# Last tile reworked: its rows are mixed before the projection instead of after, with a new PSUM operand and a new output tail

A Trainium2 kernel in raw Bass, reviewed for correctness before it was run.

## The reference

~~~python
import numpy as np
import jax
import jax.numpy as jnp
def _softmax(x, axis=-1):
    return jax.nn.softmax(x, axis=axis)
def _gelu(x):
    return jax.nn.gelu(x, approximate=True)
def _silu(x):
    return jax.nn.silu(x)
def _sigmoid(x):
    return jax.nn.sigmoid(x)
def _layernorm(x, axis=-1, eps=1e-05):
    m = jnp.mean(x, axis=axis, keepdims=True)
    v = jnp.var(x, axis=axis, keepdims=True)
    return (x - m) / jnp.sqrt(v + eps)
def _scatter_add(tgt, idx, src, axis=0):
    return tgt.at[idx].add(src)
def _segment_sum(src, seg, n):
    return jax.ops.segment_sum(src, seg, n)
kernel_name = 'mk_cond_resid_d2_seqx_r8_648957'
def setup_inputs(seed: int=0):
    np.random.seed(seed)
    _w = jnp.asarray
    def _rec_inputs():
        import jax
        import jax.numpy as jnp
        _rk = jax.random.key(seed)
        x = -7.109e-05 + 0.9999 * jax.random.normal(jax.random.fold_in(_rk, 1), (64, 32, 512), jnp.float32)
        _lenS = 32 - jax.random.randint(jax.random.fold_in(_rk, 7), (64,), 0, max(1, 32 // 4) + 1, jnp.int32)
        _lenS2 = 32 - jax.random.randint(jax.random.fold_in(_rk, 8), (64,), 0, max(1, 32 // 4) + 1, jnp.int32)
        itok_B_0_15 = jax.random.randint(jax.random.fold_in(_rk, 11), (64,), 0, 16, jnp.int32)
        itok_B_0_23 = jax.random.randint(jax.random.fold_in(_rk, 12), (64,), 0, 24, jnp.int32)
        return (x, itok_B_0_15, itok_B_0_23)
    x, itok_B_0_15, itok_B_0_23 = _rec_inputs()
    def _L0_cond_setup():
        import jax, jax.numpy as jnp
        import numpy as np
        B, C, T = (64, 32, 512)
        S, D = (16, 32)
        key = jax.random.key(seed)
        k1, k2, k3 = jax.random.split(key, 3)
        x = jax.random.normal(k1, (B, C, T), dtype=jnp.float32)
        condition = jax.random.randint(k2, (B,), 0, S, dtype=jnp.int64)
        bound = float(np.sqrt(6.0 / C))
        weights = jax.random.uniform(k3, (S, C, D), dtype=jnp.float32, minval=-bound, maxval=bound)
        return {'x': x, 'condition': condition, 'weights': weights}
    _L0_cond_all = _L0_cond_setup()
    _L0_cond_in = {k: v for k, v in _L0_cond_all.items() if k in ('weights',)}
    del _L0_cond_all
    def _L1_cond_setup():
        import jax, jax.numpy as jnp
        import numpy as np
        R = 16
        ALPHA = 32
        SCALING = ALPHA / R
        SLOTS = 32
        IN_F = 512
        OUT_F = 512
        B, T = (8, 128)
        key = jax.random.key(seed)
        k1, k2, k3, k4, k5, k6 = jax.random.split(key, 6)
        x = jax.random.normal(k1, (B, T, IN_F), dtype=jnp.float32)
        adapter_mapping = jax.random.randint(k2, (B,), 0, SLOTS, dtype=jnp.int32)
        W = jax.random.normal(k3, (OUT_F, IN_F), dtype=jnp.float32) * 0.02
        b = jax.random.normal(k4, (OUT_F,), dtype=jnp.float32) * 0.02
        lora_As = jax.random.normal(k5, (SLOTS, IN_F, R), dtype=jnp.float32) * 0.02
        lora_Bs = jax.random.normal(k6, (SLOTS, R, OUT_F), dtype=jnp.float32) * 0.02
        return {'x': x, 'adapter_mapping': adapter_mapping, 'W': W, 'b': b, 'lora_As': lora_As, 'lora_Bs': lora_Bs}
    _L1_cond_all = _L1_cond_setup()
    _L1_cond_in = {k: v for k, v in _L1_cond_all.items() if k in ('W', 'b', 'lora_As', 'lora_Bs')}
    del _L1_cond_all
    return {'x': x, 'itok_B_0_15': itok_B_0_15, 'itok_B_0_23': itok_B_0_23, 'L0_cond_weights': _L0_cond_in['weights'], 'L1_cond_W': _L1_cond_in['W'], 'L1_cond_b': _L1_cond_in['b'], 'L1_cond_lora_As': _L1_cond_in['lora_As'], 'L1_cond_lora_Bs': _L1_cond_in['lora_Bs']}
def reference(x, itok_B_0_15, itok_B_0_23, L0_cond_weights, L1_cond_W, L1_cond_b, L1_cond_lora_As, L1_cond_lora_Bs):
    import jax
    import jax.numpy as jnp
    def _L0_cond_ref(x, condition, weights):
        import jax, jax.numpy as jnp
        import numpy as np
        B, C, T = (64, 32, 512)
        S, D = (16, 32)
        W = weights[condition]
        return jnp.einsum('bct,bcd->bdt', x, W)
    def _L1_cond_ref(x, adapter_mapping, W, b, lora_As, lora_Bs):
        import jax, jax.numpy as jnp
        import numpy as np
        R = 16
        ALPHA = 32
        SCALING = ALPHA / R
        SLOTS = 32
        IN_F = 512
        OUT_F = 512
        B, T = (8, 128)
        base_out = jnp.einsum('bti,oi->bto', x, W) + b
        A = lora_As[adapter_mapping]
        Bm = lora_Bs[adapter_mapping]
        lora_h = jnp.einsum('bti,bir->btr', x, A)
        lora_out = jnp.einsum('btr,bro->bto', lora_h, Bm)
        return base_out + lora_out * SCALING
    x = x + _L0_cond_ref(x, itok_B_0_15, L0_cond_weights)
    x = x + _L1_cond_ref(x, itok_B_0_23, L1_cond_W, L1_cond_b, L1_cond_lora_As, L1_cond_lora_Bs)
    return x
_drawn_inputs = setup_inputs
def setup_inputs(seed=0):
    import zlib
    import numpy as np
    out = dict(_drawn_inputs(seed))
    spreads = {}
    factors = {'L1_cond_b': 5.712}
    for name, (base, spread) in spreads.items():
        noise = np.random.default_rng([zlib.crc32(name.encode()), seed]).standard_normal(out[name].shape)
        drawn = base * np.exp(spread * noise) if base else spread * noise
        out[name] = jnp.asarray(drawn.astype(out[name].dtype))
    for name, factor in factors.items():
        out[name] = (out[name] * factor).astype(out[name].dtype)
    return out
~~~

## The kernel before

This version passed the check below.

~~~python
from contextlib import ExitStack
import concourse.bass as bass
from concourse import mybir
F32 = mybir.dt.float32
F32R = mybir.dt.float32r
BF16 = mybir.dt.bfloat16
I32 = mybir.dt.int32
U32 = mybir.dt.uint32
ALU = mybir.AluOpType
P = 128
ALPHA = 32
def lora_residual_program(nc, first, xt, ids_row, ids_of_p, w0, bias, lora_a, lora_b, out):
    _, _, KC, _ = xt.shape
    O = out.shape[2]
    TILES = xt.shape[0] + 2
    C, S0, _ = w0.shape
    SLOTS, _, _, R = lora_a.shape
    T = KC * P
    J = P // C
    JR = J * R
    B = TILES * J
    SCALING = float(ALPHA // R)
    WARM_UP = (512,) * 8 + (256,)
    NX = 3
    NA = 3
    NB = 3
    HALF = O // 2
    X0_AT = (0, 2 * P + O)
    W_AT = (2 * P, 4 * P + O, 4 * P + 2 * O, 4 * P + 3 * O)
    X1_AT = 4 * P + KC * O
    PIECES = (0, X0_AT[1], W_AT[2], W_AT[3], X1_AT, X1_AT + T)
    PIECE_OF_X1 = 4
    DIAGONAL_HALF = tuple(k * P // HALF for k in range(KC))
    HJ = J // 2
    AC = HJ * R
    NW = AC + HALF
    WROW = AC + HALF + 2 * AC
    A_AT = (0, AC + HALF)
    MOV = (0, AC)
    H_PS = (0, HALF)
    Z_PS = (AC, 0)
    LAST = TILES - 1
    PARTS = (slice(0, HALF), slice(HALF, HALF + P), slice(HALF + P, O))
    assert C == 32 and 2 * R == 32 and J == 4 and O == T == 512 and TILES % 2 == 0
    out_rows = out.rearrange("b c t -> (b c) t")
    with ExitStack() as ctx:
        def sb(name, shape, dt):
            return ctx.enter_context(nc.sbuf_tensor(name, shape, dt))
        def sem(name):
            return ctx.enter_context(nc.semaphore(name))
        ident = sb("ident", [P, P], F32)
        own_mask = sb("own_mask", [P, P], F32)
        own_mask0 = sb("own_mask0", [JR, J, C], F32)
        zeros = sb("zeros", [P, P], BF16)
        scratch = sb("scratch", [P, 1], F32)
        ids_sb = sb("ids_sb", [1, 2 * B], I32)
        ids_p_sb = sb("ids_p_sb", [P, TILES + 1], I32)
        r_of_p = sb("r_of_p", [P, 1], F32)
        b_index = sb("b_index", [P, TILES], U32)
        b_index_slot = [sb(f"b_index_slot{s}", [P, 1], U32) for s in range(NB)]
        w0_raw = sb("w0_raw", [C, S0, C], F32)
        m_raw = [sb(f"m_raw{s}", [P, P], F32) for s in range(2)]
        m_hi = [sb(f"m_hi{s}", [P, P], F32R) for s in range(2)]
        m_lo = [sb(f"m_lo{s}", [P, P], F32R) for s in range(2)]
        first_sb = sb("first_sb", [P, PIECES[-1]], F32)
        wa = sb("wa", [P, KC, 2, 2, WROW], F32R)
        a_raw = [sb(f"a_raw{s}", [P, J, KC, R], F32) for s in range(NA)]
        a0_sb = sb("a0_sb", [P, KC, JR], F32)
        bias_sb = sb("bias_sb", [P, O], F32)
        b_raw = [sb(f"b_raw{s}", [P, O], F32) for s in range(NB)]
        b_hi = [sb(f"b_hi{s}", [P, O], F32R) for s in range(2)]
        b_lo = [sb(f"b_lo{s}", [P, O], F32R) for s in range(2)]
        x_raw = [sb(f"x_raw{n}", [P, KC, P], F32) for n in range(NX)]
        x_hi = [sb(f"x_hi{s}", [P, KC, P], F32R) for s in range(2)]
        x_lo = [sb(f"x_lo{s}", [P, KC, P], F32R) for s in range(2)]
        h_split = [sb(f"h_split{s}", [P, J, 2, R], F32R) for s in range(2)]
        ht_sb = [sb(f"ht_sb{s}", [P, P], F32R) for s in range(2)]
        ht0_sb = sb("ht0_sb", [JR, P], F32)
        z_hi = [sb(f"z_hi{s}", [P, O], F32R) for s in range(2)]
        z_lo = [sb(f"z_lo{s}", [P, O], F32R) for s in range(2)]
        z_sb = sb("z_sb", [P, HALF], F32)
        y_sb = [sb(f"y_sb{s}", [P, O], F32) for s in range(2)]
        z_ps = [ctx.enter_context(nc.psum_tensor(f"z_ps{s}", [P, 2, 512], F32)) for s in range(2)]
        y_ps = [ctx.enter_context(nc.psum_tensor(f"y_ps{s}", [P, 512], F32)) for s in range(2)]
        y_last = ctx.enter_context(nc.psum_tensor("y_last", [P, 512], F32))
        ht_ps = ctx.enter_context(nc.psum_tensor("ht_ps", [P, 512], F32))
        ids_loaded = sem("ids_loaded")
        ids_p_loaded = sem("ids_p_loaded")
        w0_loaded = sem("w0_loaded")
        bias_loaded = sem("bias_loaded")
        first_loaded = [sem(f"first_loaded{n}") for n in range(len(PIECES) - 1)]
        x_loaded = [sem(f"x_loaded{n}") for n in range(NX)]
        a_loaded = [sem(f"a_loaded{s}") for s in range(NA)]
        a1_half_loaded = [sem(f"a1_half_loaded{half}") for half in range(2)]
        b_gathered = [sem(f"b_gathered{s}") for s in range(NB)]
        y_stored = [sem(f"y_stored{s}") for s in range(2)]
        last_part_stored = sem("last_part_stored")
        zeros_ready = sem("zeros_ready")
        ident_zero = sem("ident_zero")
        ident_ready = sem("ident_ready")
        mask_zero = sem("mask_zero")
        mask0_step = sem("mask0_step")
        mask_ready = sem("mask_ready")
        m_zero = sem("m_zero")
        r_ready = sem("r_ready")
        b_index_ready = sem("b_index_ready")
        b_index_copied = sem("b_index_copied")
        w0_plus_i = sem("w0_plus_i")
        m_raw_ready = sem("m_raw_ready")
        m_hi_ready = sem("m_hi_ready")
        w_plus_i = sem("w_plus_i")
        w_hi_ready = sem("w_hi_ready")
        w_ready = sem("w_ready")
        x_hi_ready = sem("x_hi_ready")
        x_ready = sem("x_ready")
        a_hi_ready = sem("a_hi_ready")
        a_ready = sem("a_ready")
        a0_ready = sem("a0_ready")
        b_hi_ready = sem("b_hi_ready")
        b_ready = sem("b_ready")
        m_ready = sem("m_ready")
        main_done = sem("main_done")
        h_hi_ready = sem("h_hi_ready")
        h_ready = sem("h_ready")
        ht_computed = sem("ht_computed")
        ht_ready = sem("ht_ready")
        lora_done = sem("lora_done")
        z_hi_ready = sem("z_hi_ready")
        z_ready = sem("z_ready")
        z_copied = sem("z_copied")
        y_computed = sem("y_computed")
        y_ready = sem("y_ready")
        block = ctx.enter_context(nc.Block())
        def cols(half):
            return slice(half * HALF, (half + 1) * HALF)
        def x_of(u):
            if u == 1:
                return first_sb[:, X1_AT:X1_AT + T].rearrange("p (k r) -> p k r", k=KC)
            return x_raw[(u - 2) % NX][:, :, :]
        def chunks(half):
            return slice(half * KC // 2, (half + 1) * KC // 2)
        def x0_chunk(k):
            at = X0_AT[k // 2] + k % 2 * P
            return first_sb[:, at:at + P]
        def w_raw(k):
            return first_sb[:, W_AT[k]:W_AT[k] + O]
        def a_half(u, half):
            return a_raw[u % NA][:, half * HJ:(half + 1) * HJ, :, :].rearrange("p j k r -> p k j r")
        def a_place(u, half, lo):
            row, at = (0, A_AT[1] + half * AC) if u == LAST else (half, A_AT[u % 2])
            return wa[:, :, lo, row, at:at + AC].rearrange("p k (j r) -> p k j r", j=HJ)
        def h_of(u):
            if u == LAST:
                return z_ps[1][:, 0, HALF:HALF + 2 * AC].rearrange("p (a j r) -> p a j r", a=2, j=HJ)
            at = H_PS[u % 2]
            return z_ps[u % 2][:, :, at:at + AC].rearrange("p a (j r) -> p a j r", j=HJ)
        def h_part(u, e):
            return h_split[u % 2][:, :, e, :].rearrange("p (a j) r -> p a j r", a=2)
        def z_of(u, half):
            return z_ps[u % 2][:, half, Z_PS[u % 2]:Z_PS[u % 2] + HALF]
        def y_part(n):
            return (y_ps[LAST % 2][:, 0:HALF], y_last[:, 0:P], ht_ps[:, 0:P])[n]
        def w_place(k, lo):
            return wa[:, k, lo, :, AC:AC + HALF]
        def w_whole(k):
            return w_raw(k).rearrange("p (a o) -> p a o", a=2)
        @block.sync
        def _(sp):
            adapters = [sp.alloc_register(f"adapter{j}") for j in range(J)]
            def load_first(n):
                at = slice(PIECES[n], PIECES[n + 1])
                sp.dma_start(first_sb[:, at], first[:, at]).then_inc(first_loaded[n], 16)
            def load_x(u):
                if u >= 2 + NX:
                    sp.wait_ge(x_ready, u - NX + 1)
                sp.dma_start(x_raw[(u - 2) % NX][:, :, :], xt[u - 2]).then_inc(x_loaded[(u - 2) % NX], 16)
            def load_a(u):
                if u == NA:
                    sp.wait_ge(a0_ready, 1)
                elif u > NA:
                    sp.wait_ge(a_ready, 2 * (u - NA))
                sp.load(adapters, ids_sb[0:1, u * J:(u + 1) * J])
                for j in range(J):
                    slot = sp.snap(adapters[j], min_val=0, max_val=SLOTS - 1)
                    sp.dma_start(a_raw[u % NA][:, j:j + 1, :, :].rearrange("p j k r -> p j (k r)"),
                                 lora_a[bass.ds(slot, 1)].rearrange("s p k r -> p s (k r)")
                                 ).then_inc(a1_half_loaded[j // HJ] if u == 1 else a_loaded[u % NA], 16)
            def store_y(u):
                sp.wait_ge(y_ready, u + 1)
                sp.dma_start(out_rows[u * P:(u + 1) * P, :], y_sb[u % 2][:, :]).then_inc(y_stored[u % 2], 16)
            for n in range(len(PIECES) - 1):
                load_first(n)
            sp.wait_ge(ids_loaded, 16)
            load_a(1)
            load_x(2)
            sp.dma_start(w0_raw[:, :, :], w0).then_inc(w0_loaded, 16)
            load_a(2)
            load_x(3)
            for u in range(1, TILES):
                if u + 2 < TILES:
                    load_a(u + 2)
                if u == 1:
                    sp.dma_start(bias_sb[:, :], bias).then_inc(bias_loaded, 16)
                    load_x(4)
                if u + 4 < TILES:
                    load_x(u + 4)
                if u >= 2:
                    store_y(u - 2)
            store_y(LAST - 1)
            for n, at in enumerate(PARTS[:-1]):
                sp.wait_ge(y_ready, LAST + 1 + n)
                sp.dma_start(out_rows[LAST * P:(LAST + 1) * P, at],
                             y_sb[LAST % 2][:, at]).then_inc(y_stored[LAST % 2], 16)
            sp.wait_ge(y_stored[0], 16 * (TILES // 2))
            sp.wait_ge(y_stored[1], 16 * (TILES // 2 + 1))
            sp.wait_ge(last_part_stored, 16)
        @block.gpsimd
        def _(pool):
            pool.memset(ident[:, :], 0.0).then_inc(ident_zero, 1)
            for s in range(2):
                pool.memset(m_raw[s][:, :], 0.0).then_inc(m_zero, 1)
            pool.wait_ge(ident_zero, 1)
            pool.affine_select(out=ident[:, :], in_=ident[:, :], compare_op=ALU.not_equal, fill=1.0,
                               base=0, pattern=[[-1, P]], channel_multiplier=1).then_inc(ident_ready, 1)
            pool.memset(own_mask0[:, :, :], SCALING).then_inc(mask0_step, 1)
            pool.wait_ge(mask0_step, 1)
            pool.affine_select(out=own_mask0[:, :, :], in_=own_mask0[:, :, :], compare_op=ALU.is_ge, fill=0.0,
                               base=0, pattern=[[-R, J], [0, C]], channel_multiplier=1).then_inc(mask0_step, 1)
            pool.wait_ge(mask0_step, 2)
            pool.affine_select(out=own_mask0[:, :, :], in_=own_mask0[:, :, :], compare_op=ALU.is_ge, fill=0.0,
                               base=R - 1, pattern=[[R, J], [0, C]], channel_multiplier=-1).then_inc(mask0_step, 1)
            pool.wait_ge(b_index_ready, 1)
            def gather_b(u):
                s = u % NB
                if u >= NB:
                    pool.wait_ge(b_gathered[s], 16 * (u // NB))
                if u == NB:
                    pool.wait_ge(lora_done, 2)
                elif u > NB:
                    pool.wait_ge(b_ready, u - NB)
                rows = slice(0, JR if u == 0 else P)
                pool.tensor_copy(b_index_slot[s][:, :], b_index[:, u:u + 1]).then_inc(b_index_copied, 1)
                pool.wait_ge(b_index_copied, u + 1)
                pool.indirect_dma_start(
                    b_raw[s][rows, :], None, lora_b.rearrange("s r o -> (s r) o"),
                    bass.IndirectOffsetOnAxis(ap=b_index_slot[s][rows, 0:1], axis=0)).then_inc(b_gathered[s], 16)
            def split_m(u):
                s = u % 2
                pool.wait_ge(m_raw_ready, u + 1)
                if u >= 2:
                    pool.wait_ge(y_computed, u - 1)
                pool.tensor_copy(m_hi[s][:, :], m_raw[s][:, :]).then_inc(m_hi_ready, 1)
                pool.wait_ge(m_hi_ready, u + 1)
                pool.tensor_tensor(m_lo[s][:, :], m_raw[s][:, :], m_hi[s][:, :], ALU.subtract).then_inc(m_ready, 1)
            for u in range(NB):
                gather_b(u)
            for u in range(TILES):
                split_m(u)
                if u + NB < TILES:
                    gather_b(u + NB)
        @block.scalar
        def _(act):
            act.dma_start(ids_sb[:, :], ids_row).then_inc(ids_loaded, 16)
            act.dma_start(ids_p_sb[:, :], ids_of_p).then_inc(ids_p_loaded, 16)
            act.wait_ge(zeros_ready, 1)
            act.copy(scratch[:, :], zeros[:, 0:1])
            adapters0 = [act.alloc_register(f"adapter0_{j}") for j in range(J)]
            act.wait_ge(ids_loaded, 16)
            act.load(adapters0, ids_sb[0:1, 0:J])
            for j in range(J):
                slot = act.snap(adapters0[j], min_val=0, max_val=SLOTS - 1)
                act.dma_start(a_raw[0][:, j:j + 1, :, :].rearrange("p j k r -> p j (k r)"),
                              lora_a[bass.ds(slot, 1)].rearrange("s p k r -> p s (k r)")
                              ).then_inc(a_loaded[0], 16)
            conds = [act.alloc_register(f"cond{j}") for j in range(J)]
            def build_m(u):
                s = u % 2
                if u >= 2:
                    act.wait_ge(m_ready, u - 1)
                act.load(conds, ids_sb[0:1, B + u * J:B + (u + 1) * J])
                slots = [act.snap(conds[j], min_val=0, max_val=S0 - 1) for j in range(J)]
                for j in range(J):
                    q = slice(j * C, (j + 1) * C)
                    last = act.copy(m_raw[s][q, q], w0_raw[:, bass.ds(slots[j], 1), :])
                last.then_inc(m_raw_ready, 1)
            def round_x1(half):
                if half == 0:
                    act.wait_ge(first_loaded[PIECE_OF_X1], 16)
                act.copy(x_hi[1][:, chunks(half), :], x_of(1)[:, chunks(half), :]).then_inc(x_hi_ready, 1)
            def round_x(u):
                act.wait_ge(x_loaded[(u - 2) % NX], 16 * ((u - 2) // NX + 1))
                if u >= 3:
                    act.wait_ge(main_done, u - 1)
                act.copy(x_hi[u % 2][:, :, :], x_of(u)).then_inc(x_hi_ready, 1)
            def round_w(k):
                act.wait_ge(w_plus_i, k + 1)
                act.copy(w_place(k, 0), w_whole(k)).then_inc(w_hi_ready, 1)
            def round_a(u):
                if u != 1:
                    act.wait_ge(a_loaded[u % NA], 16 * J * (u // NA + (u % NA != 1)))
                if u >= 3:
                    act.wait_ge(main_done, u - 1)
                for half in range(2):
                    if u == 1:
                        act.wait_ge(a1_half_loaded[half], 16 * HJ)
                    act.copy(a_place(u, half, 0), a_half(u, half)).then_inc(a_hi_ready, 1)
            def round_b(u):
                act.wait_ge(b_gathered[u % NB], 16 * (u // NB + 1))
                if u >= 3:
                    act.wait_ge(lora_done, 2 * (u - 1))
                act.copy(b_hi[u % 2][:, :], b_raw[u % NB][:, :]).then_inc(b_hi_ready, 1)
            def round_h(u):
                act.wait_ge(main_done, u + 1)
                if u >= 3:
                    act.wait_ge(ht_computed, u - 2)
                act.copy(h_part(u, 0), h_of(u)).then_inc(h_hi_ready, 1)
            def round_z(u, half):
                act.wait_ge(lora_done, 2 * u + half + 1)
                if u >= 2:
                    act.wait_ge(y_computed, u - 1)
                act.copy(z_hi[u % 2][:, cols(half)], z_of(u, half)).then_inc(z_hi_ready, 1)
            round_w(0)
            round_w(1)
            round_w(2)
            round_x1(0)
            act.wait_ge(a_loaded[0], 16 * J)
            act.copy(a0_sb[:, :, :].rearrange("p k (j r) -> p k j r", j=J),
                     a_raw[0][:, :, :, :].rearrange("p j k r -> p k j r")).then_inc(a0_ready, 1)
            round_x1(1)
            round_a(1)
            round_w(KC - 1)
            round_x(2)
            round_a(2)
            act.wait_ge(m_zero, 2)
            act.wait_ge(w0_plus_i, 1)
            build_m(0)
            round_z(0, 0)
            round_z(0, 1)
            round_b(1)
            for u in range(2, LAST):
                round_h(u - 1)
                round_x(u + 1)
                round_a(u + 1)
                build_m(u - 1)
                for half in range(2):
                    round_z(u - 1, half)
                round_b(u)
            round_h(LAST - 1)
            round_b(LAST)
            build_m(LAST - 1)
            for half in range(2):
                round_z(LAST - 1, half)
            round_h(LAST)
            build_m(LAST)
            round_z(LAST, 0)
            act.wait_ge(lora_done, 2 * LAST + 2)
            for n in range(2):
                act.copy(z_sb[:, n * P:(n + 1) * P], z_of(LAST, 1)[:, n * P:(n + 1) * P]).then_inc(z_copied, 1)
            act.wait_ge(y_ready, LAST + len(PARTS))
            act.dma_start(out_rows[LAST * P:(LAST + 1) * P, PARTS[-1]],
                          y_sb[LAST % 2][:, PARTS[-1]]).then_inc(last_part_stored, 16)
        @block.vector
        def _(dve):
            nc.vector.memset(zeros[:, :], 0.0).then_inc(zeros_ready, 1)
            nc.vector.memset(own_mask[:, :], 0.0).then_inc(mask_zero, 1)
            dve.wait_ge(mask_zero, 1)
            for j in range(J):
                q = slice(j * C, (j + 1) * C)
                last = nc.vector.memset(own_mask[q, q], SCALING)
            last.then_inc(mask_ready, 1)
            def rest_x1(half):
                dve.wait_ge(x_hi_ready, half + 1)
                nc.vector.tensor_tensor(x_lo[1][:, chunks(half), :], x_of(1)[:, chunks(half), :],
                                        x_hi[1][:, chunks(half), :], ALU.subtract).then_inc(x_ready, 1)
            def rest_x(u):
                dve.wait_ge(x_hi_ready, u + 1)
                nc.vector.tensor_tensor(x_lo[u % 2][:, :, :], x_of(u), x_hi[u % 2][:, :, :],
                                        ALU.subtract).then_inc(x_ready, 1)
            def add_identity(k):
                dve.wait_ge(first_loaded[k], 16)
                diagonal = w_raw(k)[:, k * P:(k + 1) * P]
                nc.vector.tensor_tensor(diagonal, diagonal, ident[:, :], ALU.add).then_inc(w_plus_i, 1)
            def rest_w(k):
                dve.wait_ge(w_hi_ready, k + 1)
                nc.vector.tensor_tensor(w_place(k, 1), w_whole(k), w_place(k, 0),
                                        ALU.subtract).then_inc(w_ready, 1)
            def rest_a(u):
                for half in range(2):
                    dve.wait_ge(a_hi_ready, 2 * (u - 1) + half + 1)
                    nc.vector.tensor_tensor(a_place(u, half, 1), a_half(u, half), a_place(u, half, 0),
                                            ALU.subtract).then_inc(a_ready, 1)
            def rest_b(u):
                dve.wait_ge(b_hi_ready, u)
                nc.vector.tensor_tensor(b_lo[u % 2][:, :], b_raw[u % NB][:, :], b_hi[u % 2][:, :],
                                        ALU.subtract).then_inc(b_ready, 1)
            def rest_h(u):
                dve.wait_ge(h_hi_ready, u)
                nc.vector.tensor_tensor(h_part(u, 1), h_of(u), h_part(u, 0), ALU.subtract).then_inc(h_ready, 1)
            def mask_ht(u):
                if u == 0:
                    dve.wait_ge(main_done, 1)
                    nc.vector.tensor_tensor(ht0_sb[:, :], ht_ps[0:JR, 0:P],
                                            own_mask0[:, :, :].rearrange("p j c -> p (j c)"),
                                            ALU.mult).then_inc(ht_ready, 1)
                    return
                dve.wait_ge(ht_computed, u)
                nc.vector.tensor_tensor(ht_sb[u % 2][:, :], ht_ps[:, 0:P], own_mask[:, :],
                                        ALU.mult).then_inc(ht_ready, 1)
            def rest_z(u, half):
                dve.wait_ge(z_hi_ready, 2 * u + half + 1)
                nc.vector.tensor_tensor(z_lo[u % 2][:, cols(half)], z_of(u, half), z_hi[u % 2][:, cols(half)],
                                        ALU.subtract).then_inc(z_ready, 1)
            def finish_y(u):
                dve.wait_ge(y_computed, u + 1)
                if u >= 2:
                    dve.wait_ge(y_stored[u % 2], 16 * (u // 2))
                nc.vector.tensor_tensor(y_sb[u % 2][:, :], y_ps[u % 2][:, :], bias_sb[:, :],
                                        ALU.add).then_inc(y_ready, 1)
            def index_b():
                dve.wait_ge(ids_p_loaded, 16)
                nc.vector.tensor_copy(r_of_p[:, :], ids_p_sb[:, TILES:TILES + 1]).then_inc(r_ready, 1)
                dve.wait_ge(r_ready, 1)
                nc.vector.tensor_scalar(b_index[:, :], ids_p_sb[:, 0:TILES], float(R), r_of_p[:, 0:1],
                                        ALU.mult, ALU.add).then_inc(b_index_ready, 1)
            dve.wait_ge(ident_ready, 1)
            add_identity(0)
            add_identity(1)
            index_b()
            rest_w(0)
            for k in range(1, KC - 1):
                add_identity(k + 1)
                rest_w(k)
            rest_x1(0)
            rest_x1(1)
            rest_a(1)
            rest_w(3)
            dve.wait_ge(mask0_step, 3)
            mask_ht(0)
            dve.wait_ge(w0_loaded, 16)
            nc.vector.tensor_tensor(w0_raw[:, :, :], w0_raw[:, :, :],
                                    ident[0:C, 0:C].rearrange("p (a d) -> p a d", a=1).broadcast_to([C, S0, C]),
                                    ALU.add).then_inc(w0_plus_i, 1)
            rest_x(2)
            rest_a(2)
            rest_z(0, 0)
            rest_z(0, 1)
            rest_b(1)
            dve.wait_ge(mask_ready, 1)
            for u in range(2, LAST):
                rest_h(u - 1)
                rest_x(u + 1)
                rest_a(u + 1)
                mask_ht(u - 1)
                if u == 2:
                    dve.wait_ge(bias_loaded, 16)
                finish_y(u - 2)
                for half in range(2):
                    rest_z(u - 1, half)
                rest_b(u)
            rest_h(LAST - 1)
            mask_ht(LAST - 1)
            rest_b(LAST)
            finish_y(LAST - 2)
            rest_z(LAST - 1, 0)
            rest_z(LAST - 1, 1)
            rest_h(LAST)
            mask_ht(LAST)
            finish_y(LAST - 1)
            rest_z(LAST, 0)
            dve.wait_ge(y_stored[LAST % 2], 16 * (LAST // 2))
            for n, at in enumerate(PARTS):
                dve.wait_ge(y_computed, LAST + 1 + n)
                nc.vector.tensor_tensor(y_sb[LAST % 2][:, at], y_part(n), bias_sb[:, at], ALU.add).then_inc(y_ready, 1)
        @block.tensor
        def _(pe):
            pe.wait_ge(zeros_ready, 1)
            for columns in WARM_UP:
                nc.tensor.matmul(ht_ps[:, 0:columns].rearrange("p (a c) -> p a c", c=P), zeros[:, :],
                                 zeros[:, :].rearrange("p (a c) -> p a c", a=1).broadcast_to([P, columns // P, P]),
                                 start=True, stop=True)
            def products(u, k, target, moving, first, last):
                s = u % 2
                for lo_x, lo_w in ((0, 0), (0, 1), (1, 0)):
                    done = nc.tensor.matmul(target, (x_lo if lo_x else x_hi)[s][:, k, :], moving(lo_w),
                                            start=first and not lo_x and not lo_w, stop=last and lo_x == 1,
                                            skip_group_check=True)
                return done
            def main_chunk(u, k, half):
                s = u % 2
                if u == 1 and half == 0:
                    pe.wait_ge(w_ready, k + 1)
                    if k == KC // 2:
                        pe.wait_ge(x_ready, 2)
                elif u == 1:
                    pe.wait_ge(a_ready, 2)
                return products(u, k, z_ps[s][:, half, 0:NW],
                                lambda lo: wa[:, k, lo, half, MOV[s]:MOV[s] + NW], k == 0, k == KC - 1)
            def wait_main(u):
                pe.wait_ge(x_ready, u + (u > 1))
                pe.wait_ge(a_ready, 2 * u - (u == 1))
                if u >= 2:
                    pe.wait_ge(z_ready, 2 * (u - 1))
            def transpose_h(u):
                pe.wait_ge(h_ready, u)
                nc.tensor.transpose(ht_ps[:, 0:P],
                                    h_split[u % 2][:, :, :, :].rearrange("p j e r -> p (j e r)").bitcast(F32),
                                    ident[:, :]).then_inc(ht_computed, 1)
            def lora(u, half):
                pe.wait_ge(ht_ready, u + 1)
                if u == 0:
                    pe.wait_ge(b_gathered[0], 16)
                    nc.tensor.matmul(z_of(0, half), ht0_sb[:, :], b_raw[0][0:JR, cols(half)], start=False,
                                     stop=True, skip_group_check=True).then_inc(lora_done, 1)
                    return
                pe.wait_ge(b_ready, u)
                for b_part in (b_hi, b_lo):
                    last = nc.tensor.matmul(z_of(u, half), ht_sb[u % 2][:, :], b_part[u % 2][:, cols(half)],
                                            start=False, stop=True, skip_group_check=True)
                last.then_inc(lora_done, 1)
            def mix(u):
                s = u % 2
                pe.wait_ge(z_ready, 2 * u + 2)
                pe.wait_ge(m_ready, u + 1)
                if u >= 2:
                    pe.wait_ge(y_ready, u - 1)
                nc.tensor.matmul(y_ps[s][:, :], m_hi[s][:, :], z_hi[s][:, :], start=True, stop=False,
                                 skip_group_check=True)
                nc.tensor.matmul(y_ps[s][:, :], m_lo[s][:, :], z_hi[s][:, :], start=False, stop=False,
                                 skip_group_check=True)
                nc.tensor.matmul(y_ps[s][:, :], m_hi[s][:, :], z_lo[s][:, :], start=False, stop=True,
                                 skip_group_check=True).then_inc(y_computed, 1)
            def mix_last_half():
                s = LAST % 2
                pe.wait_ge(z_hi_ready, 2 * LAST + 1)
                pe.wait_ge(m_ready, LAST + 1)
                pe.wait_ge(y_ready, LAST - 1)
                nc.tensor.matmul(y_part(0), m_hi[s][:, :], z_hi[s][:, cols(0)], start=True, stop=False,
                                 skip_group_check=True)
                nc.tensor.matmul(y_part(0), m_lo[s][:, :], z_hi[s][:, cols(0)], start=False, stop=False,
                                 skip_group_check=True)
                pe.wait_ge(z_ready, 2 * LAST + 1)
                nc.tensor.matmul(y_part(0), m_hi[s][:, :], z_lo[s][:, cols(0)], start=False, stop=True,
                                 skip_group_check=True).then_inc(y_computed, 1)
            def mix_last_quarter(n):
                pe.wait_ge(z_copied, n + 1)
                nc.tensor.matmul(y_part(1 + n), m_raw[LAST % 2][:, :], z_sb[:, n * P:(n + 1) * P], start=True,
                                 stop=True, skip_group_check=True).then_inc(y_computed, 1)
            def first_chunk(k):
                pe.wait_ge(first_loaded[k], 16)
                for half in (1 - DIAGONAL_HALF[k], DIAGONAL_HALF[k]):
                    if half == DIAGONAL_HALF[k]:
                        pe.wait_ge(w_plus_i, k + 1)
                    nc.tensor.matmul(z_of(0, half), x0_chunk(k), w_raw(k)[:, cols(half)], start=k == 0,
                                     stop=k == KC - 1, skip_group_check=True)
            for k in range(KC):
                first_chunk(k)
            pe.wait_ge(a0_ready, 1)
            for k in range(KC):
                last = nc.tensor.matmul(ht_ps[0:JR, 0:P], a0_sb[:, k, :], x0_chunk(k), start=k == 0,
                                        stop=k == KC - 1, skip_group_check=True)
            last.then_inc(main_done, 1)
            for u in range(1, LAST):
                wait_main(u)
                main_chunk(u, 0, 0)
                main_chunk(u, *((1, 0) if u == 1 else (0, 1)))
                if u >= 2:
                    mix(u - 2)
                    transpose_h(u - 1)
                main_chunk(u, *((0, 1) if u == 1 else (1, 0)))
                main_chunk(u, 1, 1)
                lora(u - 1, 0)
                lora(u - 1, 1)
                main_chunk(u, 2, 0)
                main_chunk(u, 2, 1)
                main_chunk(u, 3, 0)
                main_chunk(u, 3, 1).then_inc(main_done, 1)
            def last_chunk(k, half):
                n = (HALF + 2 * AC, HALF)[half]
                return products(LAST, k, z_ps[1][:, half, 0:n], lambda lo: wa[:, k, lo, half, AC:AC + n],
                                k == 0, k == KC - 1)
            wait_main(LAST)
            last_chunk(0, 0)
            last_chunk(1, 0)
            transpose_h(LAST - 1)
            mix(LAST - 2)
            lora(LAST - 1, 0)
            lora(LAST - 1, 1)
            last_chunk(2, 0)
            last_chunk(3, 0).then_inc(main_done, 1)
            last_chunk(0, 1)
            last_chunk(1, 1)
            transpose_h(LAST)
            mix(LAST - 1)
            lora(LAST, 0)
            last_chunk(2, 1)
            last_chunk(3, 1)
            lora(LAST, 1)
            mix_last_half()
            mix_last_quarter(0)
            mix_last_quarter(1)
def kernel(**inputs):
    import numpy as _np
    import concourse.bacc as _bacc
    from concourse import mybir as _mybir
    from concourse.bass_utils import run_bass_kernel_spmd as _run
    x = _np.asarray(inputs["x"])
    B, C, T = x.shape
    J, KC = P // C, T // P
    TILES = B // J
    cond = _np.asarray(inputs["itok_B_0_15"])
    adapter = _np.asarray(inputs["itok_B_0_23"])
    w0 = _np.asarray(inputs["L0_cond_weights"])
    lora_a = _np.asarray(inputs["L1_cond_lora_As"])
    R = lora_a.shape[2]
    xt = x.reshape(TILES, P, KC, P).transpose(0, 3, 2, 1)
    x0 = xt[0].reshape(P, T)
    wt = _np.asarray(inputs["L1_cond_W"]).T.reshape(KC, P, -1).transpose(1, 0, 2)
    ids_of_p = _np.repeat(adapter.reshape(TILES, J).T, C, axis=0)
    ids_of_p[:, 0] = adapter[_np.arange(P) // R % J]
    laid = {
        "first": _np.concatenate([x0[:, 0:2 * P], wt[:, 0], x0[:, 2 * P:], wt[:, 1], wt[:, 2], wt[:, 3],
                                  xt[1].reshape(P, T)], axis=1),
        "xt": xt[2:],
        "ids_row": _np.concatenate([adapter, cond]).astype(_np.int32).reshape(1, 2 * B),
        "ids_of_p": _np.concatenate([ids_of_p, (_np.arange(P) % R).reshape(P, 1)], axis=1).astype(_np.int32),
        "w0": w0.transpose(1, 0, 2),
        "bias": _np.broadcast_to(_np.asarray(inputs["L1_cond_b"]), (P, T)),
        "lora_a": lora_a.reshape(-1, KC, P, R).transpose(0, 2, 1, 3),
        "lora_b": _np.asarray(inputs["L1_cond_lora_Bs"]),
    }
    nc = _bacc.Bacc("TRN2", target_bir_lowering=False, num_devices=1)
    arrays, args = {}, []
    for name in laid:
        a = _np.ascontiguousarray(laid[name])
        arrays[f"in_{name}"] = a
        args.append(nc.dram_tensor(f"in_{name}", a.shape, _mybir.dt.from_np(a.dtype), kind="ExternalInput").ap())
    args.append(nc.dram_tensor("out", x.shape, _mybir.dt.float32, kind="ExternalOutput").ap())
    lora_residual_program(nc, *args)
    r = _run(nc, [arrays], core_ids=[0])
    return r.results[0]["out"]
~~~

## The change

The tail of the kernel was a chain of projection, LoRA, copy or split of z, mix with M, and bias. Because M mixes rows and the projection acts on columns, the two commute. The last tile therefore forms its transposed mixed input early, as `x_last` from untransposed rows and `m_last`, during tile `LAST - 2`. Its projection plus LoRA then gives the output directly, so DVE only adds the bias from `z_ps` in three parts and the z split and final mixes disappear.

~~~diff
--- before.py
+++ after.py
@@ -59,8 +59,9 @@
         b_index = sb("b_index", [P, TILES], U32)
         b_index_slot = [sb(f"b_index_slot{s}", [P, 1], U32) for s in range(NB)]
         w0_raw = sb("w0_raw", [C, S0, C], F32)
         m_raw = [sb(f"m_raw{s}", [P, P], F32) for s in range(2)]
+        m_last = sb("m_last", [P, P], F32)
         m_hi = [sb(f"m_hi{s}", [P, P], F32R) for s in range(2)]
         m_lo = [sb(f"m_lo{s}", [P, P], F32R) for s in range(2)]
         first_sb = sb("first_sb", [P, PIECES[-1]], F32)
         wa = sb("wa", [P, KC, 2, 2, WROW], F32R)
@@ -77,13 +78,12 @@
         ht_sb = [sb(f"ht_sb{s}", [P, P], F32R) for s in range(2)]
         ht0_sb = sb("ht0_sb", [JR, P], F32)
         z_hi = [sb(f"z_hi{s}", [P, O], F32R) for s in range(2)]
         z_lo = [sb(f"z_lo{s}", [P, O], F32R) for s in range(2)]
-        z_sb = sb("z_sb", [P, HALF], F32)
         y_sb = [sb(f"y_sb{s}", [P, O], F32) for s in range(2)]
         z_ps = [ctx.enter_context(nc.psum_tensor(f"z_ps{s}", [P, 2, 512], F32)) for s in range(2)]
         y_ps = [ctx.enter_context(nc.psum_tensor(f"y_ps{s}", [P, 512], F32)) for s in range(2)]
-        y_last = ctx.enter_context(nc.psum_tensor("y_last", [P, 512], F32))
+        x_last = ctx.enter_context(nc.psum_tensor("x_last", [P, 512], F32))
         ht_ps = ctx.enter_context(nc.psum_tensor("ht_ps", [P, 512], F32))
         ids_loaded = sem("ids_loaded")
         ids_p_loaded = sem("ids_p_loaded")
         w0_loaded = sem("w0_loaded")
@@ -126,17 +126,20 @@
         ht_ready = sem("ht_ready")
         lora_done = sem("lora_done")
         z_hi_ready = sem("z_hi_ready")
         z_ready = sem("z_ready")
-        z_copied = sem("z_copied")
+        m_last_ready = sem("m_last_ready")
+        x_last_computed = sem("x_last_computed")
         y_computed = sem("y_computed")
         y_ready = sem("y_ready")
         block = ctx.enter_context(nc.Block())
         def cols(half):
             return slice(half * HALF, (half + 1) * HALF)
         def x_of(u):
             if u == 1:
                 return first_sb[:, X1_AT:X1_AT + T].rearrange("p (k r) -> p k r", k=KC)
+            if u == LAST:
+                return x_last[:, :].rearrange("p (k r) -> p k r", k=KC)
             return x_raw[(u - 2) % NX][:, :, :]
         def chunks(half):
             return slice(half * KC // 2, (half + 1) * KC // 2)
         def x0_chunk(k):
@@ -157,10 +160,8 @@
         def h_part(u, e):
             return h_split[u % 2][:, :, e, :].rearrange("p (a j) r -> p a j r", a=2)
         def z_of(u, half):
             return z_ps[u % 2][:, half, Z_PS[u % 2]:Z_PS[u % 2] + HALF]
-        def y_part(n):
-            return (y_ps[LAST % 2][:, 0:HALF], y_last[:, 0:P], ht_ps[:, 0:P])[n]
         def w_place(k, lo):
             return wa[:, k, lo, :, AC:AC + HALF]
         def w_whole(k):
             return w_raw(k).rearrange("p (a o) -> p a o", a=2)
@@ -216,10 +217,10 @@
             sp.wait_ge(last_part_stored, 16)
         @block.gpsimd
         def _(pool):
             pool.memset(ident[:, :], 0.0).then_inc(ident_zero, 1)
-            for s in range(2):
-                pool.memset(m_raw[s][:, :], 0.0).then_inc(m_zero, 1)
+            for m in (*m_raw, m_last):
+                pool.memset(m[:, :], 0.0).then_inc(m_zero, 1)
             pool.wait_ge(ident_zero, 1)
             pool.affine_select(out=ident[:, :], in_=ident[:, :], compare_op=ALU.not_equal, fill=1.0,
                                base=0, pattern=[[-1, P]], channel_multiplier=1).then_inc(ident_ready, 1)
             pool.memset(own_mask0[:, :, :], SCALING).then_inc(mask0_step, 1)
@@ -253,9 +254,9 @@
                 pool.wait_ge(m_hi_ready, u + 1)
                 pool.tensor_tensor(m_lo[s][:, :], m_raw[s][:, :], m_hi[s][:, :], ALU.subtract).then_inc(m_ready, 1)
             for u in range(NB):
                 gather_b(u)
-            for u in range(TILES):
+            for u in range(LAST):
                 split_m(u)
                 if u + NB < TILES:
                     gather_b(u + NB)
         @block.scalar
@@ -273,23 +274,26 @@
                               lora_a[bass.ds(slot, 1)].rearrange("s p k r -> p s (k r)")
                               ).then_inc(a_loaded[0], 16)
             conds = [act.alloc_register(f"cond{j}") for j in range(J)]
             def build_m(u):
-                s = u % 2
-                if u >= 2:
+                m = m_last if u == LAST else m_raw[u % 2]
+                if 2 <= u < LAST:
                     act.wait_ge(m_ready, u - 1)
                 act.load(conds, ids_sb[0:1, B + u * J:B + (u + 1) * J])
                 slots = [act.snap(conds[j], min_val=0, max_val=S0 - 1) for j in range(J)]
                 for j in range(J):
                     q = slice(j * C, (j + 1) * C)
-                    last = act.copy(m_raw[s][q, q], w0_raw[:, bass.ds(slots[j], 1), :])
-                last.then_inc(m_raw_ready, 1)
+                    last = act.copy(m[q, q], w0_raw[:, bass.ds(slots[j], 1), :])
+                last.then_inc(m_last_ready if u == LAST else m_raw_ready, 1)
             def round_x1(half):
                 if half == 0:
                     act.wait_ge(first_loaded[PIECE_OF_X1], 16)
                 act.copy(x_hi[1][:, chunks(half), :], x_of(1)[:, chunks(half), :]).then_inc(x_hi_ready, 1)
             def round_x(u):
-                act.wait_ge(x_loaded[(u - 2) % NX], 16 * ((u - 2) // NX + 1))
+                if u == LAST:
+                    act.wait_ge(x_last_computed, 1)
+                else:
+                    act.wait_ge(x_loaded[(u - 2) % NX], 16 * ((u - 2) // NX + 1))
                 if u >= 3:
                     act.wait_ge(main_done, u - 1)
                 act.copy(x_hi[u % 2][:, :, :], x_of(u)).then_inc(x_hi_ready, 1)
             def round_w(k):
@@ -330,9 +334,9 @@
             round_a(1)
             round_w(KC - 1)
             round_x(2)
             round_a(2)
-            act.wait_ge(m_zero, 2)
+            act.wait_ge(m_zero, 3)
             act.wait_ge(w0_plus_i, 1)
             build_m(0)
             round_z(0, 0)
             round_z(0, 1)
@@ -344,19 +348,16 @@
                 build_m(u - 1)
                 for half in range(2):
                     round_z(u - 1, half)
                 round_b(u)
+                if u == LAST - 3:
+                    build_m(LAST)
             round_h(LAST - 1)
             round_b(LAST)
             build_m(LAST - 1)
             for half in range(2):
                 round_z(LAST - 1, half)
             round_h(LAST)
-            build_m(LAST)
-            round_z(LAST, 0)
-            act.wait_ge(lora_done, 2 * LAST + 2)
-            for n in range(2):
-                act.copy(z_sb[:, n * P:(n + 1) * P], z_of(LAST, 1)[:, n * P:(n + 1) * P]).then_inc(z_copied, 1)
             act.wait_ge(y_ready, LAST + len(PARTS))
             act.dma_start(out_rows[LAST * P:(LAST + 1) * P, PARTS[-1]],
                           y_sb[LAST % 2][:, PARTS[-1]]).then_inc(last_part_stored, 16)
         @block.vector
@@ -465,13 +466,14 @@
             rest_z(LAST - 1, 1)
             rest_h(LAST)
             mask_ht(LAST)
             finish_y(LAST - 1)
-            rest_z(LAST, 0)
             dve.wait_ge(y_stored[LAST % 2], 16 * (LAST // 2))
             for n, at in enumerate(PARTS):
-                dve.wait_ge(y_computed, LAST + 1 + n)
-                nc.vector.tensor_tensor(y_sb[LAST % 2][:, at], y_part(n), bias_sb[:, at], ALU.add).then_inc(y_ready, 1)
+                dve.wait_ge(lora_done, 2 * LAST + 1 + n)
+                half = at.start // HALF
+                nc.vector.tensor_tensor(y_sb[LAST % 2][:, at], z_of(LAST, half)[:, at.start % HALF:(at.stop - 1) % HALF + 1],
+                                        bias_sb[:, at], ALU.add).then_inc(y_ready, 1)
         @block.tensor
         def _(pe):
             pe.wait_ge(zeros_ready, 1)
             for columns in WARM_UP:
@@ -528,24 +530,22 @@
                 nc.tensor.matmul(y_ps[s][:, :], m_lo[s][:, :], z_hi[s][:, :], start=False, stop=False,
                                  skip_group_check=True)
                 nc.tensor.matmul(y_ps[s][:, :], m_hi[s][:, :], z_lo[s][:, :], start=False, stop=True,
                                  skip_group_check=True).then_inc(y_computed, 1)
-            def mix_last_half():
-                s = LAST % 2
-                pe.wait_ge(z_hi_ready, 2 * LAST + 1)
-                pe.wait_ge(m_ready, LAST + 1)
-                pe.wait_ge(y_ready, LAST - 1)
-                nc.tensor.matmul(y_part(0), m_hi[s][:, :], z_hi[s][:, cols(0)], start=True, stop=False,
-                                 skip_group_check=True)
-                nc.tensor.matmul(y_part(0), m_lo[s][:, :], z_hi[s][:, cols(0)], start=False, stop=False,
-                                 skip_group_check=True)
-                pe.wait_ge(z_ready, 2 * LAST + 1)
-                nc.tensor.matmul(y_part(0), m_hi[s][:, :], z_lo[s][:, cols(0)], start=False, stop=True,
-                                 skip_group_check=True).then_inc(y_computed, 1)
-            def mix_last_quarter(n):
-                pe.wait_ge(z_copied, n + 1)
-                nc.tensor.matmul(y_part(1 + n), m_raw[LAST % 2][:, :], z_sb[:, n * P:(n + 1) * P], start=True,
-                                 stop=True, skip_group_check=True).then_inc(y_computed, 1)
+            def mix_x_last():
+                slot = (LAST - 2) % NX
+                pe.wait_ge(x_loaded[slot], 16 * ((LAST - 2) // NX + 1))
+                pe.wait_ge(m_last_ready, 1)
+                for k in range(KC):
+                    last = nc.tensor.matmul(x_of(LAST)[:, k, :], x_raw[slot][:, k, :], m_last[:, :], start=True,
+                                            stop=True, skip_group_check=True)
+                last.then_inc(x_last_computed, 1)
+            def lora_last_part(n):
+                at = slice(PARTS[n].start - HALF, PARTS[n].stop - HALF)
+                for b_part in (b_hi, b_lo):
+                    last = nc.tensor.matmul(z_of(LAST, 1)[:, at], ht_sb[LAST % 2][:, :], b_part[LAST % 2][:, PARTS[n]],
+                                            start=False, stop=True, skip_group_check=True)
+                last.then_inc(lora_done, 1)
             def first_chunk(k):
                 pe.wait_ge(first_loaded[k], 16)
                 for half in (1 - DIAGONAL_HALF[k], DIAGONAL_HALF[k]):
                     if half == DIAGONAL_HALF[k]:
@@ -571,8 +571,10 @@
                 lora(u - 1, 0)
                 lora(u - 1, 1)
                 main_chunk(u, 2, 0)
                 main_chunk(u, 2, 1)
+                if u == LAST - 2:
+                    mix_x_last()
                 main_chunk(u, 3, 0)
                 main_chunk(u, 3, 1).then_inc(main_done, 1)
             def last_chunk(k, half):
                 n = (HALF + 2 * AC, HALF)[half]
@@ -593,12 +595,10 @@
             mix(LAST - 1)
             lora(LAST, 0)
             last_chunk(2, 1)
             last_chunk(3, 1)
-            lora(LAST, 1)
-            mix_last_half()
-            mix_last_quarter(0)
-            mix_last_quarter(1)
+            lora_last_part(1)
+            lora_last_part(2)
 def kernel(**inputs):
     import numpy as _np
     import concourse.bacc as _bacc
     from concourse import mybir as _mybir
@@ -611,17 +611,18 @@
     adapter = _np.asarray(inputs["itok_B_0_23"])
     w0 = _np.asarray(inputs["L0_cond_weights"])
     lora_a = _np.asarray(inputs["L1_cond_lora_As"])
     R = lora_a.shape[2]
-    xt = x.reshape(TILES, P, KC, P).transpose(0, 3, 2, 1)
+    x_rows = x.reshape(TILES, P, KC, P)
+    xt = x_rows.transpose(0, 3, 2, 1)
     x0 = xt[0].reshape(P, T)
     wt = _np.asarray(inputs["L1_cond_W"]).T.reshape(KC, P, -1).transpose(1, 0, 2)
     ids_of_p = _np.repeat(adapter.reshape(TILES, J).T, C, axis=0)
     ids_of_p[:, 0] = adapter[_np.arange(P) // R % J]
     laid = {
         "first": _np.concatenate([x0[:, 0:2 * P], wt[:, 0], x0[:, 2 * P:], wt[:, 1], wt[:, 2], wt[:, 3],
                                   xt[1].reshape(P, T)], axis=1),
-        "xt": xt[2:],
+        "xt": _np.concatenate([xt[2:-1], x_rows[-1:]]),
         "ids_row": _np.concatenate([adapter, cond]).astype(_np.int32).reshape(1, 2 * B),
         "ids_of_p": _np.concatenate([ids_of_p, (_np.arange(P) % R).reshape(P, 1)], axis=1).astype(_np.int32),
         "w0": w0.transpose(1, 0, 2),
         "bias": _np.broadcast_to(_np.asarray(inputs["L1_cond_b"]), (P, T)),
~~~

## The check

The check is the build for the chip, then a run in the instruction-level simulator with its race detector on. The run must end, and the outputs must be finite and agree with the reference within bounds. The ways it can end:

A. it passes
B. a data race: two accesses to the same memory (SBUF, PSUM or DRAM) that nothing orders, a PSUM bank conflict among them
C. a semaphore race: a wait that different increments can meet, or an increment or clear that is not ordered with a wait and can change what the wait sees
D. deadlock or hang: instructions wait on each other for ever, whether the build finds the cycle, the simulator stops, or the run times out
E. NaN or inf turns up in an output or on the way
F. wrong values: finite, but they differ from the reference by more than the check allows
G. a read of memory that was never written or still holds another tile's data, or an access out of bounds
H. the build refuses the kernel: no space, an operand or instruction that the hardware rules do not allow, or a check of the builder such as low-precision accumulation
I. the chip stops the program with an error

## The review, before the run

Sizes: TILES = 16, LAST = 15, KC = 4, NX = 3, HALF = 256, AC = 32.

**Algebra and layout.** `xt` keeps 14 entries, and the last now has rows on partitions. `matmul(x_of(LAST)[:, k, :], x_raw[slot][:, k, :], m_last[:, :])` contracts over rows c and gives [t, d], the transposed layout that `x_hi` expects. Adapters are constant within each 32-row block, so M commutes with A·B. The values look right. `x_last` is a full fp32 product and is then split hi/lo as before.

**x_raw slot.** Slot (15-2)%3 = 1 carries u = 3, 6, 9, 12, 15, so `x_loaded[1]` ends at 80. PE waits for 16*(13//3+1) = 80. `load_x(15)` waits for `x_ready` 13, which is `rest_x(12)`. Nothing reloads the slot afterwards. Safe.

**m_last.** Three memsets, `wait_ge(m_zero, 3)`, then `build_m(15)` at the end of ACT trip 12. PE trip 13 already needs `h_ready` 12, whose producer chain starts in ACT trip 13, so `m_last_ready` adds no cycle. `m_raw_ready` and `m_ready` count tiles 0 to 14 in order, matching `range(LAST)`.

**x_last.** The bank has no other user. Four single-matmul groups with `start=True` do not accumulate, so clearing the bank's bits does no harm. ACT waits for `x_last_computed`, and DVE follows through `x_hi_ready` 16. Reuse of `x_hi[1]` is covered by `main_done` 14. PE finishes trip 13 before ACT trip 14 needs the data, so there is no deadlock.

**Tail counts.** `lora_done` is 30 after tile 14, 31 after `lora(15, 0)`, then 32 and 33. DVE waits for 31, 32 and 33. `y_ready` reaches 18, which ACT waits for. `y_stored[1]` reaches 7+2 = 9 stores, 144. All match.

**Slices.** Part 0 is bank 0 columns 0:256, part 1 is bank 1 columns 0:128, and part 2 is bank 1 columns 128:256. The modulo arithmetic gives exactly these.

**Accumulation.** `last_chunk(0, 1)` starts the group once and the LoRA matmuls use `start=False` on columns already written. Nothing is cleared in between.

**Capacity and operands.** PSUM still uses eight banks. SBUF gains 512 bytes and loses 1024 per partition. Each DVE operation has one PSUM input.

**Least trusted place: the last two output parts.** PE runs `lora_last_part(1)` and then `lora_last_part(2)` with no wait between them. The first raises `lora_done` to 32. That releases DVE to run `tensor_tensor` on `z_of(LAST, 1)[:, 0:128]`. At that moment PE is free to write `z_of(LAST, 1)[:, 128:256]`, two more matmuls.

Both ranges lie in `z_ps[1][:, 1, :]`, one 2 KiB bank, on all 128 partitions. No semaphore orders PE's second part against DVE's first read: DVE's wait for 33 comes only after the part-1 read. The bytes are disjoint, but the bank and quadrants are the same. The Trainium skill's PSUM page says a TensorE write with a VectorE read on one bank × quadrant is a collision, even at disjoint columns.

The old tail avoided this. `y_part` put its three parts in `y_ps[1]`, `y_last` and `ht_ps`, so DVE read one bank while PE wrote another. ACT also read z half 1 only after all of `lora(LAST, 1)`. The other overlaps stay separate: DVE's part 0 reads bank 0 while `last_chunk(2, 1)` and `last_chunk(3, 1)` write bank 1, and `round_h(LAST)` reads bank 0 while `last_chunk(0, 1)` writes bank 1.

The overlap is likely in time too, since PE's second part is queued directly behind the increment. A detector working at bank granularity must report it; one comparing only bytes would let it through, and the values would then be right. A repair is to make DVE wait for `lora_done` 33 before reading either half-1 part, or to put the two parts in different banks.

Chances: A 0.26, B 0.65, C 0.02, D 0.02, E 0.005, F 0.015, G 0.01, H 0.01, I 0.01.

Forecast: B

## The result

The version failed with a data race.

~~~text
PsumBankConflict: PSUM bank conflict (core 0): DVE READ(z_ps1) and the earlier PE WRITE(z_ps1) both use PSUM bank 3, partitions 0-31, and nothing orders them: the earlier instruction is PE instruction #509 and engine DVE is only synchronized with PE instructions through #507. Two engines may not access one 2048-byte PSUM bank within the same 32-partition quadrant at the same time, reads included and whether or not their bytes overlap (here partitions 0-127 on PE and 0-127 on DVE): the bank is one single-ported RAM per partition and the hardware does not arbitrate. On trn2 the NEFF runs to completion and NRT reports TRAINIUM_NC_ERROR_TYPE_PSUM_COLLISION (NRT_EXEC_COMPLETED_WITH_ERR, code 1004), a colliding read can return corrupted data and a colliding Activation or DVE write is mostly dropped; measured for every pairing of a PE write, an Activation read or write and a DVE read or write in one block, clean across quadrants and across banks. Order the two with a semaphore wait, or put them on different banks. (neuron-cc's scheduler fences such pairs, in a pass concourse does not run; Tile serializes the accesses to each PSUM bank.)
Prior Instruction I-2719 :  PE Matmult out=[dt.float32@z_ps1_set+640:[[1024, 128], [1, 128]]] in=[dt.float32r@b_lo1_set+384:[[512, 128], [1, 128]], dt.float32r@ht_sb1_set:[[128, 128], [1, 128]]] start_tensor_calc=False stop_tensor_calc=True tile_size=(128, 128) tile_position=(0, 0)  update:S[lora_done]++1
Current Instruction I-2021 : DVE TensorTensor wait:S[lora_done]>=32 out=[dt.float32@y_sb1_set+256:[[512, 128], [1, 128]]] in=[dt.float32@z_ps1_set+512:[[1024, 128], [1, 128]], dt.float32@bias_sb_set+256:[[512, 128], [1, 128]]] op=AluOpType.add  update:S[y_ready]++1
~~~

## The repair

A later version passed the same check. Against the failing version:

~~~diff
--- before.py
+++ after.py
@@ -40,7 +40,7 @@
     H_PS = (0, HALF)
     Z_PS = (AC, 0)
     LAST = TILES - 1
-    PARTS = (slice(0, HALF), slice(HALF, HALF + P), slice(HALF + P, O))
+    PARTS = (slice(0, HALF), slice(HALF, O))
     assert C == 32 and 2 * R == 32 and J == 4 and O == T == 512 and TILES % 2 == 0
     out_rows = out.rearrange("b c t -> (b c) t")
     with ExitStack() as ctx:
@@ -213,7 +213,7 @@
                 sp.dma_start(out_rows[LAST * P:(LAST + 1) * P, at],
                              y_sb[LAST % 2][:, at]).then_inc(y_stored[LAST % 2], 16)
             sp.wait_ge(y_stored[0], 16 * (TILES // 2))
-            sp.wait_ge(y_stored[1], 16 * (TILES // 2 + 1))
+            sp.wait_ge(y_stored[1], 16 * (TILES // 2))
             sp.wait_ge(last_part_stored, 16)
         @block.gpsimd
         def _(pool):
@@ -470,9 +470,8 @@
             dve.wait_ge(y_stored[LAST % 2], 16 * (LAST // 2))
             for n, at in enumerate(PARTS):
                 dve.wait_ge(lora_done, 2 * LAST + 1 + n)
-                half = at.start // HALF
-                nc.vector.tensor_tensor(y_sb[LAST % 2][:, at], z_of(LAST, half)[:, at.start % HALF:(at.stop - 1) % HALF + 1],
-                                        bias_sb[:, at], ALU.add).then_inc(y_ready, 1)
+                nc.vector.tensor_tensor(y_sb[LAST % 2][:, at], z_of(LAST, n), bias_sb[:, at],
+                                        ALU.add).then_inc(y_ready, 1)
         @block.tensor
         def _(pe):
             pe.wait_ge(zeros_ready, 1)
@@ -539,12 +538,6 @@
                     last = nc.tensor.matmul(x_of(LAST)[:, k, :], x_raw[slot][:, k, :], m_last[:, :], start=True,
                                             stop=True, skip_group_check=True)
                 last.then_inc(x_last_computed, 1)
-            def lora_last_part(n):
-                at = slice(PARTS[n].start - HALF, PARTS[n].stop - HALF)
-                for b_part in (b_hi, b_lo):
-                    last = nc.tensor.matmul(z_of(LAST, 1)[:, at], ht_sb[LAST % 2][:, :], b_part[LAST % 2][:, PARTS[n]],
-                                            start=False, stop=True, skip_group_check=True)
-                last.then_inc(lora_done, 1)
             def first_chunk(k):
                 pe.wait_ge(first_loaded[k], 16)
                 for half in (1 - DIAGONAL_HALF[k], DIAGONAL_HALF[k]):
@@ -596,8 +589,7 @@
             lora(LAST, 0)
             last_chunk(2, 1)
             last_chunk(3, 1)
-            lora_last_part(1)
-            lora_last_part(2)
+            lora(LAST, 1)
 def kernel(**inputs):
     import numpy as _np
     import concourse.bacc as _bacc
~~~

## Which parts matter

Each of these was run through the same check:

- the repair without its part at lines 473 to 475 (from `half = at.start // HALF`) of the failing version: passed the check
- the repair without its part at lines 542 to 547 (from `def lora_last_part(n):`) of the failing version: passed the check
- only the part of the repair at lines 43 to 43 (from `PARTS = (slice(0, HALF), slice(HALF, HALF + P), slice(HALF + P, O))`) of the failing version: was refused by the build ("IndexError: tuple index out of range /   line 639, in kernel: lora_residual_program(nc, *args) /   line 476, in lora_residual_program: @block.tensor")
- only the part of the repair at lines 473 to 475 (from `half = at.start // HALF`) of the failing version: was refused by the build ("AssertionError: tensor_tensor free size mismatch: AP[0] has 128 elements per partition, AP[1] has 256 elements per partition /   line 638, in kernel: lora_residual_program(nc, *args) /   line 363, in lora_residual_program: @block.vector")
- only the part of the repair at lines 599 to 600 (from `lora_last_part(1)`) of the failing version: deadlocked ("DeadlockException: Deadlock detected! / simulate(): machine quiescent with 6 timeline(s) still parked — deadlock: /   core 0 I-1694: parked on SemWait { wait: SyncWait { sync_type: semaphore, id: 158, ant_name: Some("y_ready"), wait_mode: sem_ge_imm, wait_value: Some(18), wait_reg: None }, receive_overhead_ns: 4 }")
- the repair without its part at lines 43 to 43 (from `PARTS = (slice(0, HALF), slice(HALF, HALF + P), slice(HALF + P, O))`) of the failing version: was refused by the build ("AssertionError: tensor_tensor free size mismatch: AP[0] has 128 elements per partition, AP[1] has 256 elements per partition /   line 631, in kernel: lora_residual_program(nc, *args) /   line 363, in lora_residual_program: @block.vector")

## Why

**Where the fault is.** PE ends the program with `lora_last_part(1)` and then `lora_last_part(2)`. Each issues two matmuls, with `b_hi` and then `b_lo`, and raises `lora_done` on the second. Between the two calls there is no wait.

LAST is 15 and `Z_PS[1]` is 0. So `z_of(LAST, 1)` is `z_ps[1][:, 1, 0:256]`, inside one 512-column fp32 bank. Part 1 fills its columns 0:128 and part 2 fills columns 128:256.

**How the message arises.**
- `lora_done` is 30 after tile 14 and 31 after `lora(LAST, 0)`. The `b_lo` matmul of part 1 makes it 32.
- In its trip with n = 1, DVE passes `dve.wait_ge(lora_done, 2 * LAST + 1 + n)` at 32. It then reads `z_ps1_set+512`, which is half 1, columns 0:128.
- PE has already been let go into part 2. The reported write is `z_ps1_set+640` from `b_lo1_set+384`, the second matmul of part 2 (512 + 128 columns, 256 + 128 in B).
- The tool says DVE is "only synchronized with PE instructions through #507". That fits the matmul that raised the count to 32. #508 and #509 are then the two matmuls of part 2, and #509 is the one reported.

Of the `lora_done` counts, only 33 would order #509 before a DVE read, and DVE waits for 33 one trip later. The columns are disjoint, but the bank and the 32-partition quadrants are the same.

The earlier version did not have this. ACT read half 1 only after `act.wait_ge(lora_done, 2 * LAST + 2)`, and `y_part` spread the three parts over three PSUM tensors.

**What cures it.** `PARTS` becomes two slices, and `lora(LAST, 1)` replaces the two part calls. After the `last_chunk` products, the LoRA term of half 1 is now added by two matmuls with one increment, on the last. DVE's second trip waits for 32, which follows both writes, and reads the whole half. No PE write to that bank remains unordered with the read. The order is real, so this is a cure and not a silenced check.

**What the runs decide.**
- Without the rewritten DVE lines the repair passed. For the slices 0:256 and 256:512 the old arithmetic already gives halves 0 and 1 with columns 0:256. Those lines are tidying.
- Without the deletion of `lora_last_part` it passed. The function is then dead code.
- Without the `PARTS` line the build refuses: a 128-column part meets a 256-column half. The `PARTS` line alone fails with an IndexError, since `PARTS[2]` is gone.
- The call change alone deadlocked. In code order, DVE's third trip waits for `lora_done` 33, and ACT later waits for `y_ready` 18 at its end. With one call, PE raises `lora_done` to only 2 × 16 = 32. DVE stays in its third trip, `y_ready` stays at 17, and ACT is parked as the tool shows.

The changed count `16 * (TILES // 2)` for `y_stored[1]` follows from having one part store less on SP: 7 + 1 = 8 stores, 128, where the old wait asked for 144. Leaving it out should hang SP (not run).

**Not settled.** Keeping three parts and making DVE wait for 33 before its first half-1 read should also order the accesses (not run). Dropping both tidying pieces at once was not run. The failing version's output values were not shown.

## On a chip

Yes, if the two accesses overlap in time, which nothing in the code prevents, though no timing is shown. The Trainium skill's PSUM page and the tool message both say that a TensorE write and a VectorE read on one bank and quadrant are not arbitrated, even at disjoint columns: the run completes with status 1004 and the read can return wrong data. No chip run of this kernel is shown.

## The review in hindsight

The review forecast B and named the reported pair: DVE's read of half-1 columns 0:128 against PE's `lora_last_part(2)` write to columns 128:256.

The deciding step was to set the semaphore value beside the bank rather than the columns: "The first raises `lora_done` to 32", while "DVE's wait for 33 comes only after the part-1 read". Comparing with the old tail showed what had been lost, namely the separate banks of `y_part` and ACT's wait for the whole of `lora(LAST, 1)`.

Its clearance of the neighbouring overlaps, such as DVE reading bank 0 of `z_ps[1]` while `last_chunk(2, 1)` writes bank 1, agrees with the repaired version, which keeps that overlap and passes.

The 0.26 left for a pass rested on whether the detector works by bank or by byte, and the tool message answers that: by bank. Its suggested repair of waiting for 33 was not run, and the actual repair merges the two parts instead.

## What to carry to other kernels

When a PSUM result is cut into column parts so that a reader can start early, check banks as well as columns: if the next part is written to the same 2 KiB bank and quadrant, the semaphore for the first part does not order the reader against that write. Check that the reader waits for the last of those writes, that the writer waits for the read before the next of them, or that the parts lie in different banks, and check every other access to each bank in the same way. When the number of parts changes, recount every semaphore that counts them; changing only the matmul calls here turned the race into a deadlock.
